# A change to a kernel

A Trainium2 kernel in raw Bass. Each change is traced through the code before it is run; then its result is given, and at the end why.

## The inputs

From the reference program:

~~~python
kernel_name = 'mk_sandwich_d2_jaxref_r8_529ce3'
~~~

The reference program's inputs, by name, type and shape:

~~~text
L0_attn_x: float32 [2, 1024, 128]
L0_attn_w_rms_mix: float32 [128]
L0_attn_w_rms_ffn: float32 [128]
L0_attn_Wg: float32 [128, 128]
L0_attn_bg: float32 [128]
L0_attn_Wv: float32 [128, 128]
L0_attn_bv: float32 [128]
L0_attn_Wd: float32 [128, 128]
L0_attn_bd: float32 [128]
L0_attn_W_gate: float32 [128, 384]
L0_attn_W_up: float32 [128, 384]
L0_attn_W_out: float32 [384, 128]
L0_ffn_Wqkv: float32 [6, 128, 3072]
L0_ffn_q_scale: float32 [6, 64]
L0_ffn_k_scale: float32 [6, 64]
L0_ffn_Wo: float32 [6, 1024, 128]
L0_ffn_ln_g: float32 [6, 128]
L0_ffn_ln_b: float32 [6, 128]
L0_ffn_W1: float32 [6, 128, 682]
L0_ffn_b1: float32 [6, 682]
L0_ffn_W2: float32 [6, 341, 128]
L0_ffn_b2: float32 [6, 128]
L1_attn_W_qkv: float32 [384, 128]
L1_attn_W_out: float32 [128, 128]
L1_ffn_gate_w: float32 [128, 8]
L1_ffn_Wg: float32 [8, 128, 256]
L1_ffn_Wu: float32 [8, 128, 256]
L1_ffn_Wd: float32 [8, 256, 128]
~~~

## The kernel

This version passes the check below. Parts that the changes do not touch are left out, as marked.

~~~python
import concourse.bass as bass
import numpy as np
from concourse import mybir
from contextlib import ExitStack
F32 = mybir.dt.float32
BF16 = mybir.dt.bfloat16
ALU = mybir.AluOpType
ACT = mybir.ActivationFunctionType
AX = mybir.AxisListType
P = 128
B, S, D = 2, 1024, 128
NT = S // P
HALF = 512
NH = S // HALF
DEPTH, HEADS, DH, WIN = 6, 16, 64, 32
PAIRS = HEADS // 2
CH = 4
CB = NT // CH
# ... lines 19 to 22 left out
NE, EI, TOPK = 8, 256, 128
# ... lines 24 to 26 left out
LAYERS = 6
class Flow:
    def __init__(self, ctx, nc, name):
        self.sem = ctx.enter_context(nc.semaphore(name))
        self.used = 0
    def take(self, n=1):
        self.used += n
        return self.used
    def peek(self, n):
        return self.used + n
# ... lines 37 to 40 left out
def mixed_layers_kernel(nc, a, out, stages):
    ctx = ExitStack()
    with ctx:
        def sb(name, shape, dt=F32):
            return ctx.enter_context(nc.sbuf_tensor(name, shape, dt))
        def flow(name):
            return Flow(ctx, nc, name)
        X = sb("X", [P, B * NT, D])
        XT = sb("XT", [P, B, S])
        XN = sb("XN", [P, S])
        YT = sb("YT", [P, S])
        NTOK = sb("NTOK", [P, NT, D])
        XS = sb("XS", [P, S])
        XS1 = sb("XS1", [P, S])
        ident = sb("ident", [P, P])
        identb = sb("identb", [P, P], BF16)
        bandmask = sb("bandmask", [P, 2, 2, 2 * WIN], BF16)
# ... lines 58 to 64 left out
        WQ = sb("WQ", [P, PAIRS * 384])
        WO = sb("WO", [P, PAIRS, D])
# ... lines 67 to 72 left out
        COSL = sb("COSL", [P, NT, 256])
        SINL = sb("SINL", [P, NT, 256])
# ... lines 75 to 77 left out
        XB = sb("XB", [P, CH, 512])
        VS = sb("VS", [P, CH, CB, P])
        SQ = sb("SQ", [P, 2, 8, DH])
        N2 = sb("N2", [P, 2, 8])
        RN = sb("RN", [P, 2, 8])
        R1 = sb("R1", [P, CB, 256])
        R1B = sb("R1B", [P, CB, 256])
        R2 = sb("R2", [P, CB, 256])
        RR = sb("RR", [P, CB, 256])
        QK = sb("QK", [P, 2, CB, 2, P])
        NMX = sb("NMX", [P, 4])
        PB = sb("PB", [P, 2, 4, 2 * WIN])
        PSUMS = sb("PSUMS", [P, 2, 4])
        RO = sb("RO", [P, 2, 4])
# ... lines 92 to 94 left out
        PS = ctx.enter_context(nc.psum_tensor("PS", [P, 8, HALF], F32))
# ... lines 96 to 104 left out
        WOA = BIG[:, 1152:1152 + FA].rearrange("p (j n) -> p j n", j=3)
        PA = BIG[:, 1536:1541]
        bandmask_f32 = BIG[:, 7168:7168 + 3 * KW].rearrange("p (m k) -> p m k", m=3)
        with nc.Block() as block:
# ... lines 109 to 121 left out
            def _(act):
                act.wait_ge(mask_loaded, 16)
                for g in range(4):
                    rows, keys = slice(WIN * g, WIN * g + WIN), slice(WIN * g, WIN * g + 2 * WIN)
# ... lines 126 to 141 left out
        to_tokens = flow("tile_transposed_to_tokens")
# ... lines 143 to 149 left out
        def norm(tokens=None, features=None, rms=False, eps=1e-5, dst=None, scale=None, bias=None,
                 residual=None):
            src = tokens if tokens is not None else (lambda t: bank_tiles(0, t))
            with nc.Block() as block:
# ... lines 154 to 169 left out
                def _(dve):
                    def statistics(tiles):
# ... lines 172 to 179 left out
                        cols = slice(tiles[0], tiles[0] + 4)
                        if rms:
# ... lines 182 to 184 left out
                            nc.vector.scalar_tensor_tensor(ve[:, cols], ms[:, cols], eps, mv[:, cols, 1],
                                                           ALU.add, ALU.add).then_inc(var_in.sem, 1)
# ... lines 187 to 189 left out
                    def normalise(tiles):
                        dve.wait_ge(rstd_in.sem, rstd_in.take())
                        done = ntok_in if dst is not None else res_in
                        for t in tiles:
                            if rms:
                                nc.vector.tensor_scalar(NTOK[:, t, :], src(t), rstd[:, t:t + 1], None,
                                                        ALU.mult).then_inc(done.sem, 1)
# ... lines 197 to 210 left out
                def _(pool):
                    for h in range(NH):
                        cols = slice(4 * h, 4 * h + 4)
# ... lines 214 to 231 left out
        if "A" in stages:
# ... lines 233 to 247 left out
            with nc.Fori(0, B) as b:
                norm(tokens=x_tiles(b), dst=XS[:, :])
                norm(features=XS, rms=True, eps=1e-6, dst=XN[:, :], scale=PA[:, 0:1])
                with nc.Block() as block:
# ... lines 252 to 259 left out
                    def _(act):
                        for h in range(NH):
                            cols = slice(h * HALF, (h + 1) * HALF)
# ... lines 263 to 269 left out
                    def _(dve):
                        for h in range(NH):
                            cols = slice(h * HALF, (h + 1) * HALF)
# ... lines 273 to 276 left out
                            nc.vector.tensor_scalar(SCA[:, cols], SCA[:, cols], 0.998, 0.001,
                                                    ALU.mult, ALU.add).then_inc(scan_in.sem, 1)
# ... lines 279 to 286 left out
                with nc.Block() as block:
                    @block.tensor
                    def _(pe):
                        for h in range(NH):
                            cols = slice(h * HALF, (h + 1) * HALF)
                            for j in range(3):
                                i = 3 * h + j
                                if i >= 2:
                                    pe.wait_ge(hidden_in.sem, hidden_in.peek(i - 1))
# ... lines 296 to 301 left out
                        for h in range(NH):
                            pe.wait_ge(hidden_in.sem, hidden_in.take(3))
                            for j in range(3):
                                mm = nc.tensor.matmul(PS[:, 4 + h, :], WOA[:, j, :],
                                                      HT[:, j, h * HALF:(h + 1) * HALF],
                                                      start=j == 0, stop=j == 2)
                            mm.then_inc(ffn_in.sem, 1)
# ... lines 309 to 317 left out
                    def _(dve):
                        for i in range(3 * NH):
                            h, j = i // 3, i % 3
                            dve.wait_ge(gates_act.sem, gates_act.take())
                            nc.vector.tensor_tensor(GSA[i % 2], PS[:, 2 * (i % 2), :], SGA[:, i % 2, :],
                                                    ALU.mult).then_inc(silu_in.sem, 1)
                            dve.wait_ge(ups_in.sem, ups_in.take())
                            dve.wait_ge(silu_in.sem, silu_in.take())
                            nc.vector.tensor_tensor(HT[:, j, h * HALF:(h + 1) * HALF], GSA[i % 2],
                                                    PS[:, 2 * (i % 2) + 1, :], ALU.mult)\
                                .then_inc(hidden_in.sem, 1)
                        for h in range(NH):
                            dve.wait_ge(ffn_in.sem, ffn_in.take())
                            nc.vector.tensor_tensor(YT[:, h * HALF:(h + 1) * HALF], PS[:, 4 + h, :],
                                                    X1[:, h * HALF:(h + 1) * HALF], ALU.add)
# ... lines 333 to 335 left out
        if "B" in stages:
            XSb = (XS, XS1)
            XBf = XB[:, :, :].rearrange("p c n -> p (c n)")
            VX = XB[:, :, 0:256].rearrange("p c (j n) -> p c j n", j=CB)
            COSk, SINk, R1k = (COSL, COSL1), (SINL, SINL1), (R1, R1B)
            SINs = [t[:, :, :].rearrange("p t (g v d) -> p t g v d", v=2, d=DH // 2) for t in SINk]
            R2s = R2[:, :, :].rearrange("p j (g v d) -> p j g v d", v=2, d=DH // 2)
            RRg = RR[:, :, :].rearrange("p j (g d) -> p (j g) d", d=DH)
            QKg = [QK[:, k, :, :, :].rearrange("p j k (h d) -> p (j k h) d", d=DH) for k in range(2)]
            SLOT = PAIRS * CH
            SLOTS = LAYERS * B
            TOTAL = SLOTS * SLOT
            PQ, TQ, SC, PX, PO = PS[:, 0:2, :], PS[:, 2, :], PS[:, 3:5, :], PS[:, 5, :], PS[:, 6:8, :]
            wq_dma = flow("wqkv_of_pair_dma")
            wq_in = flow("wqkv_of_pair_ready")
            layer_dma = flow("layer_weights_dma")
            layer_pe = flow("layer_weights_ready_for_pe")
            layer_act = flow("layer_weights_ready_for_act")
            layer_dve = flow("layer_weights_ready_for_dve")
            qks_dma = flow("qk_scales_dma")
            qks_in = flow("qk_scales_ready")
            qks_free = flow("qk_scales_used")
            table_in = flow("rotary_tables_scaled")
# ... lines 359 to 365 stand in the diff
            qkt_ps = flow("qk_transposed_in_psum")
# ... lines 367 to 374 stand in the diff
            vp_in = flow("values_and_transposed_probabilities_copied")
            v_in = flow("values_of_chunk_ready")
            vs_dma = flow("shifted_values_dma")
            vs_in = flow("shifted_values_ready")
            o_ps = flow("attention_out_in_psum")
            o_free = flow("attention_out_copied")
            x_in = flow("attention_residual_added")
            x_in_dve = flow("attention_residual_written")
            shift_in = flow("shifted_half_ready")
            xn_in = flow("normalised_half_ready")
            wo_in = flow("projected_half_in_psum")
# ... lines 386 to 391 left out
            xs_in = flow("shifted_layer_output_ready")
# ... lines 393 to 408 left out
            def make_tables(vec, l):
                for k, (dst, src) in enumerate(((COSk[l % 2], COS0), (SINk[l % 2], SIN0))):
                    vec.tensor_tensor(dst[:, :, :], src[:, :, :],
                                      QKS[:, k, :].unsqueeze(1).to_broadcast([P, NT, 256]), ALU.mult)\
                        .then_inc(table_in.sem, 1)
# ... lines 414 to 423 left out
            def there(m):
                return 0 <= m < TOTAL
            def where(m):
                return m // SLOT // B, m // SLOT % B, m % SLOT // CH, m % CH
# ... lines 428 to 435 left out
            WOUT, TOKS, FEAT, DOWN = (6, 7), (2, 5), (6, 7), (5, 3)
            def tokens_of(h):
                return [(t, PS[:, TOKS[h], (t % 4) * P:(t % 4 + 1) * P]) for t in range(4 * h, 4 * h + 4)]
            with nc.Block() as block:
                @block.sync
                def _(sp):
# ... lines 442 to 452 left out
                    sp.sem_inc(wq_in.sem, PAIRS)
                    sp.sem_inc(xs_in.sem, 4)
                    for g in range(-1, TOTAL + 3):
                        l, b, pair, c = where(g + 1)
                        loading = there(g) and where(g)[1] == B - 1 and g % CH == CH - 1 and where(g)[0] + 1 < LAYERS
                        if loading:
                            sp.wait_ge(wq_dma.sem, wq_dma.take(16))
                            sp.sem_inc(wq_in.sem, 1)
                        if there(g + 1):
                            sp.wait_ge(v_in.sem, v_in.take())
                            sp.dma_start(VS[WIN:P, c, :, :], VX[0:P - WIN, c, :, :]).then_inc(vs_dma.sem, 16)
# ... lines 464 to 466 left out
                            else:
                                o = (c - 1) * 512 + P
                                last = XBf[P - WIN:P, o:o + 768].rearrange("p (j n) -> p j n", j=2)
                                sp.dma_start(VS[0:WIN, c, :, :], last[:, :, 0:P]).then_inc(vs_dma.sem, 16)
                            sp.wait_ge(vs_dma.sem, vs_dma.take(32))
                            sp.sem_inc(vs_in.sem, 1)
                            if b == B - 1 and c == CH - 1 and l + 1 < LAYERS:
                                cols = slice(pair * 384, (pair + 1) * 384)
                                sp.dma_start(WQ[:, cols], a["wqkv"][l + 1, :, cols]).then_inc(wq_dma.sem, 16)
                        if g % (B * SLOT) == 6 and 1 <= g // (B * SLOT) < LAYERS - 1:
                            sp.wait_ge(qks_free.sem, qks_free.take())
                            load_scales(g // (B * SLOT) + 1)
                        if g % (B * SLOT) == 12:
                            sp.wait_ge(layer_dma.sem, layer_dma.take(4 * 16))
                            for f in (layer_pe, layer_act, layer_dve):
                                sp.sem_inc(f.sem, 1)
                            if g // (B * SLOT) < LAYERS - 1:
                                sp.wait_ge(qks_dma.sem, qks_dma.take(16))
                                sp.sem_inc(qks_in.sem, 1)
                        ffn = feed_forward_at(g)
                        if ffn and ffn[1] == B - 1 and ffn[0] + 1 < LAYERS:
                            sp.wait_ge(ffn_sp.sem, ffn_sp.take())
                            load_layer(ffn[0] + 1)
                    for f in (wq_dma, v_in, vs_dma, qks_free, layer_dma, qks_dma, ffn_sp):
                        f.settle(sp)
                @block.tensor
                def _(pe):
                    def feed_forward(l, b, g):
                        def project(h, heads):
                            for hp in heads:
                                mm = nc.tensor.matmul(PS[:, WOUT[h], :], WO[:, hp, :],
                                                      OTS[:, hp, h * HALF:(h + 1) * HALF],
                                                      start=hp == 0, stop=hp == PAIRS - 1)
                            if hp == PAIRS - 1:
                                mm.then_inc(wo_in.sem, 1)
                        def to_token_major(h):
# ... lines 503 to 505 left out
                            tr.then_inc(to_tokens.sem, 1)
                        def to_feature_major(h):
                            for t in range(4):
                                pe.wait_ge(ntok_in.sem, ntok_in.take())
                                tr = nc.tensor.transpose(PS[:, FEAT[h], t * P:(t + 1) * P],
                                                         NTOK[:, 4 * h + t, :], ident[:, :])
                            tr.then_inc(nfeat_in.sem, 1)
# ... lines 513 to 519 stand in the diff
                            if i >= 2:
                                used = i - 1 if i < 4 else i - 4
                                pe.wait_ge(gelu_free.sem, gelu_free.peek(used))
                            gate, up = GU[i % 2]
                            nc.tensor.matmul(gate[0:w, :], W1[:, FI + j * P:FI + j * P + w],
                                             XN[:, cols], start=True, stop=True).then_inc(gate_in.sem, 1)
                            nc.tensor.matmul(up[0:w, :], W1[:, j * P:j * P + w],
                                             XN[:, cols], start=True, stop=True).then_inc(up_in.sem, 1)
                        def down(h):
                            pe.wait_ge(gelu_free.sem, gelu_free.take(3))
                            for j, w in enumerate(FJ):
                                mm = nc.tensor.matmul(PS[:, DOWN[h], :], W2[0:w, j, :],
                                                      HB[0:w, j, h * HALF:(h + 1) * HALF],
                                                      start=j == 0, stop=j == 2)
                            mm.then_inc(wo_in.sem, 1)
# ... lines 535 to 550 left out
                        down(1)
                    def step(g):
                        values, probs, ffn = there(g + 1), there(g - 2), feed_forward_at(g)
                        if there(g):
                            pe.wait_ge(qk_in.sem, qk_in.take())
                            for k in range(2):
                                for j in range(CB):
# ... lines 558 to 565 stand in the diff
                            for h in range(2):
                                last = nc.tensor.transpose(
                                    PX[:, 256 + h * P:256 + (h + 1) * P],
                                    PB[:, g % 2, 2 * h:2 * h + 2, :].rearrange("p t k -> p (t k)"),
                                    ident[:, :])
                        if values:
                            l, b, pair, c = where(g + 1)
                            for j in range(CB):
                                t0 = (CB * c + j) * P
                                last = nc.tensor.matmul(PX[:, j * P:(j + 1) * P], XSb[b][:, t0:t0 + P],
                                                        WQ[:, pair * 384 + 256:(pair + 1) * 384],
                                                        start=True, stop=True)
                        if values or probs:
# ... lines 579 to 596 stand in the diff
                                        rows = slice(DH * h, DH * h + DH)
                                        t0 = window_start(c, w, t)
                                        mm = nc.tensor.matmul(
                                            SC[WIN * w:WIN * w + WIN, h, DH * t:DH * t + DH],
                                            QKT[rows, 0, WIN + t0:2 * WIN + t0],
# ... lines 602 to 651 stand in the diff
                def _(act):
                    def feed_forward(l, b):
                        def shift(h):
                            act.wait_ge(x_in.sem, x_in.take())
                            first = 1 if h == 0 else 0
                            nc.scalar.activation(
                                YT[D // 2:P, h * HALF + first:(h + 1) * HALF],
                                XT[D // 2:P, b, h * HALF - 1 + first:(h + 1) * HALF - 1],
                                ACT.Copy).then_inc(shift_in.sem, 1)
# ... lines 661 to 670 left out
                        def shift_out(h):
                            act.wait_ge(xo_in.sem, xo_in.take())
                            first = 1 if h == 0 else 0
                            nc.scalar.activation(
                                XSb[b][D // 2:P, h * HALF + first:(h + 1) * HALF],
                                XT[D // 2:P, b, h * HALF - 1 + first:(h + 1) * HALF - 1],
                                ACT.Copy).then_inc(xs_in.sem, 1)
# ... lines 678 to 683 left out
                            gelu(i)
                        affine(1)
                        for i in range(3, 6):
                            gelu(i)
                        if l + 1 < LAYERS:
                            for h in range(NH):
# ... lines 690 to 710 stand in the diff
                            nc.scalar.activation(
                                OTS[:, pair, c * CB * P:(c + 1) * CB * P]
# ... lines 713 to 718 stand in the diff
                                for t in range(2):
                                    u = 2 * h + t
                                    ex = nc.scalar.activation(PB[:, g % 2, u, :],
# ... lines 722 to 728 stand in the diff
                        step(g)
                    for f in (proj_in, qkt_ps, vp_ps, o_ps, nmx_in, layer_act, x_in, nfeat_in, gate_in, xo_in):
                        f.settle(act)
                @block.vector
                def _(dve):
                    def feed_forward(l, b):
                        def residual(h):
                            dve.wait_ge(wo_in.sem, wo_in.take())
                            cols = slice(h * HALF, (h + 1) * HALF)
                            nc.vector.tensor_tensor(XT[:, b, cols], XT[:, b, cols], PS[:, WOUT[h], :], ALU.add)\
                                .then_inc(x_in_dve.sem, 1)
                            dve.wait_ge(x_in_dve.sem, x_in_dve.take())
                            dve.sem_inc(x_in.sem, 1)
                            nc.vector.tensor_copy(YT[0:D // 2, cols], XT[0:D // 2, b, cols])\
                                .then_inc(shift_in.sem, 1)
                        def statistics(h):
                            dve.wait_ge(to_tokens.sem, to_tokens.take())
# ... lines 746 to 751 left out
                            nc.vector.tensor_scalar(ve[:, 4 * h:4 * h + 4], mv[:, 4 * h:4 * h + 4, 1],
                                                    1e-5, None, ALU.add).then_inc(var_in.sem, 1)
                        def normalise(h):
                            dve.wait_ge(rstd_in.sem, rstd_in.take())
                            for t, tile in tokens_of(h):
                                nc.vector.tensor_scalar(NTOK[:, t, :], tile, mv[:, t, 0:1],
                                                        rstd[:, t:t + 1], ALU.subtract, ALU.mult)\
                                    .then_inc(ntok_in.sem, 1)
                        def gated(i):
# ... lines 761 to 763 left out
                            nc.vector.scalar_tensor_tensor(
                                HB[0:w, j, h * HALF:(h + 1) * HALF], GU[i % 2][1][0:w, :],
                                PL[0:w, 2 + j:3 + j], GL[i % 2][0:w, :], ALU.add, ALU.mult)\
                                .then_inc(gelu_free.sem, 1)
                        def add_out(h):
                            dve.wait_ge(wo_in.sem, wo_in.take())
                            cols = slice(h * HALF, (h + 1) * HALF)
                            nc.vector.scalar_tensor_tensor(XT[:, b, cols], PS[:, DOWN[h], :], PL[:, 8:9],
                                                           XT[:, b, cols], ALU.add, ALU.add)\
                                .then_inc(xo_dve.sem, 1)
                            dve.wait_ge(xo_dve.sem, xo_dve.take())
                            if l + 1 < LAYERS:
                                dve.sem_inc(xo_in.sem, 1)
                            if h == NH - 1:
                                dve.sem_inc(ffn_pe.sem, 1)
                                if b == B - 1 and l + 1 < LAYERS:
                                    dve.sem_inc(ffn_sp.sem, 1)
                            if l + 1 < LAYERS:
                                nc.vector.tensor_copy(XSb[b][0:D // 2, cols], XT[0:D // 2, b, cols])\
                                    .then_inc(xs_in.sem, 1)
                        if b == 0:
                            dve.wait_ge(layer_dve.sem, layer_dve.take())
# ... lines 786 to 791 left out
                        gated(1)
                        normalise(1)
                        for i in range(2, 4):
                            gated(i)
                        add_out(0)
                        gated(4)
# ... lines 798 to 855 stand in the diff
                def _(pool):
                    def feed_forward(l, b):
                        for h in range(NH):
                            pool.wait_ge(var_in.sem, var_in.take())
                            nc.gpsimd.tensor_tensor(rstd[:, 4 * h:4 * h + 4], ve[:, 4 * h:4 * h + 4],
                                                    minus_half[:, 0:4], ALU.pow).then_inc(rstd_in.sem, 1)
                        if b == 0 and l + 1 < LAYERS:
                            pool.wait_ge(qks_in.sem, qks_in.take())
                            make_tables(nc.gpsimd, l + 1)
# ... lines 865 to 872 stand in the diff
                            nc.gpsimd.tensor_tensor(RN[:, g % 2, :], N2[:, g % 2, :], minus_half[:, :],
                                                    ALU.pow)
                        if feed_forward_at(g):
                            feed_forward(*feed_forward_at(g))
                    for g in range(-3, TOTAL + 3):
                        step(g)
                    for f in (rot_in, n2_in, var_in, qks_in):
                        f.settle(pool)
            with nc.Fori(0, B) as b:
                with nc.Block() as block:
                    @block.scalar
                    def _(act):
                        nc.scalar.activation(YT[:, :], XT[:, :, :].rearrange("p b s -> p (b s)")
                                             [:, bass.ds(b * S, S)], ACT.Copy)
                norm(features=YT, residual=x_batch(b))
        if "C" in stages:
            WC = BIG[:, 0:384]
# ... lines 890 to 905 left out
            CMASK = SQ[:, 0, :, :].rearrange("p g d -> p (g d)").rearrange("p (j n) -> p j n", n=P)
            VM = [r[:, :, :].rearrange("p a b -> p (a b)").rearrange("p (j n) -> p j n", n=P)
# ... lines 908 to 953 left out
            with nc.Fori(0, B) as b:
                norm(tokens=x_tiles(b), dst=XN[:, :])
                with nc.Block() as block:
                    @block.tensor
                    def _(pe):
                        for h in range(NH):
                            mm = nc.tensor.matmul(PS[:, h, :], WC[:, 256:384], XN[:, h * HALF:(h + 1) * HALF],
                                                  start=True, stop=True)
                        mm.then_inc(k_ps.sem, 1)
                        for t in range(NT):
                            if t >= 2:
                                pe.wait_ge(qv_free.sem, qv_free.peek(t - 1))
# ... lines 966 to 997 left out
                    def _(dve):
# ... lines 999 to 1003 left out
                        nc.vector.tensor_reduce(qh, SQ8, AX.X, ALU.max).then_inc(qs_in.sem, 1)
# ... lines 1005 to 1013 left out
                        nc.vector.tensor_tensor_scan(ZR, ONES, KE, 0.0, ALU.mult, ALU.add).then_inc(z_in.sem, 1)
# ... lines 1015 to 1028 left out
                        nc.vector.tensor_scalar(XS[:, :], ZR, 1e-9, None, ALU.add).then_inc(z_in.sem, 1)
# ... lines 1030 to 1039 left out
                with nc.Block() as block:
                    @block.tensor
                    def _(pe):
                        for t in range(NT + 1):
# ... lines 1044 to 1046 left out
                            for pair in range(2):
                                if 0 <= t - 1 < NT:
                                    pe.wait_ge(a_in.sem, a_in.take())
                                if t < NT:
                                    for g in (2 * pair, 2 * pair + 1):
                                        mm = nc.tensor.matmul(
# ... lines 1053 to 1056 left out
                            if 0 <= t - 1 < NT:
# ... lines 1058 to 1062 left out
                                for j in range(4):
                                    for g in range(4):
                                        rows = slice(32 * g, 32 * g + 32)
                                        mm = nc.tensor.matmul(PS[rows, 5, 0:P], VM[(t - 1) % 2][:, j, rows],
# ... lines 1067 to 1153 left out
        if "D" in stages:
            WGU = BIG[:, 0:NE * 2 * EI]
            WD = BIG[:, 4096:4096 + NE * 2 * D]
            GW = BIG[:, 6144:6144 + NE]
# ... lines 1158 to 1171 left out
            ONEHOT_T = COSL[:, 4:8, :].rearrange("p a b -> p (a b)")
# ... lines 1173 to 1176 left out
            SGD, GSD, HD, HTD = SQ[:, 0, 0:4, :].rearrange("p a b -> p (a b)"), R1[:, 0, :], \
# ... lines 1178 to 1219 left out
            with nc.Fori(0, B) as b:
                norm(tokens=x_tiles(b), dst=XN[:, :])
                with nc.Block() as block:
                    @block.tensor
                    def _(pe):
                        for t in range(NT):
                            mm = nc.tensor.matmul(PS[:, 0, NE * t:NE * t + NE], XN[:, t * P:(t + 1) * P], GW,
# ... lines 1227 to 1296 left out
            with nc.Fori(0, B) as b:
# ... lines 1298 to 1321 left out
                with nc.Block() as block:
                    @block.tensor
                    def _(pe):
                        def step(n, i):
                            now, coming = 0 <= n, 0 <= n + 1 < NE
                            if coming:
                                pe.wait_ge(hot_in.sem, hot_in.take())
                                for t in range(NT):
                                    mm = nc.tensor.matmul(
# ... lines 1331 to 1512 left out
~~~

## The check

Each version is built for the chip and then run in the instruction-level simulator with its race detector on. The run must end, and the outputs must be finite and agree with the reference within bounds. A version can fail by a data race, a semaphore race, a deadlock, NaN or inf, wrong values, a read of memory that it has not written, or a refusal by the build. The simulator fills memory that was never written with NaN and refuses most reads of bytes that still belong to an earlier tile.

## Change 1, to the kernel above

~~~diff
--- before.py
+++ after.py
@@ -359,7 +359,6 @@
             proj_in = flow("qkv_in_psum")
             rot_in = flow("rotation_products_ready")
             sq_in = flow("squares_ready")
-            pq_free = flow("qkv_banks_read")
             n2_in = flow("square_norms_ready")
             rr_in = flow("rotated_and_rnorm_ready")
             qk_in = flow("rotated_scaled_ready")
@@ -367,8 +366,7 @@
             qkt_in = flow("qk_feature_major_ready")
             sc_in = flow("head_scores_in_psum")
             nmx_in = flow("head_max_ready")
-            p_in = flow("probabilities_ready")
-            sc_free = flow("score_banks_read")
+            sc_free = flow("probabilities_ready_and_score_banks_read")
             ro_in = flow("softmax_sums_inverted")
             pn_in = flow("probabilities_normalised")
             vp_ps = flow("values_and_transposed_probabilities_in_psum")
@@ -513,7 +511,7 @@
                         def gate_and_up(i):
                             h, j = i // 3, i % 3
                             cols, w = slice(h * HALF, (h + 1) * HALF), FJ[j]
-                            if i == 0 and g + 3 < TOTAL:
+                            if i == 0 and there(g):
                                 pe.wait_ge(sc_free.sem, sc_free.peek(1))
                             if j == 0:
                                 pe.wait_ge(xn_in.sem, xn_in.take())
@@ -558,8 +556,52 @@
                                     tr = nc.tensor.transpose(TQ[:, (2 * k + j) * P:(2 * k + j + 1) * P],
                                                              QK[:, g % 2, j, k, :], ident[:, :])
                             tr.then_inc(qkt_ps.sem, 1)
+                        if there(g + 3):
+                            l, b, pair, c = where(g + 3)
+                            if g + 3 > 1:
+                                pe.wait_ge(rot_in.sem, g + 2)
+                            if g + 3 > 0 and (g + 3) % SLOT == 0:
+                                pe.wait_ge(xs_in.sem, xs_in.take(4))
+                            if b == 0 and c == 0:
+                                pe.wait_ge(wq_in.sem, wq_in.take())
+                            for j in range(CB):
+                                t0 = (CB * c + j) * P
+                                mm = nc.tensor.matmul(PQ[:, (g + 3) % 2, j * 256:(j + 1) * 256],
+                                                      XSb[b][:, t0:t0 + P],
+                                                      WQ[:, pair * 384:pair * 384 + 256],
+                                                      start=True, stop=True)
+                            mm.then_inc(proj_in.sem, 1)
+                        if there(g) or there(g - 3):
+                            pe.wait_ge(vp_in.sem, vp_in.take())
+                        if there(g):
+                            pe.sem_inc(v_in.sem, 1)
+                        if there(g - 3):
+                            c = (g - 3) % CH
+                            if g - 3 > 0:
+                                pe.wait_ge(o_free.sem, o_free.take())
+                            for w in range(4):
+                                for t in range(2):
+                                    for h in range(2):
+                                        keys = slice(2 * WIN * t, 2 * WIN * t + 2 * WIN)
+                                        vals = VX if w % 2 else VS
+                                        cols = 256 + P * h + WIN * w
+                                        mm = nc.tensor.matmul(
+                                            PO[DH * h:DH * h + DH, t, WIN * w:WIN * w + WIN],
+                                            vals[keys, c, w // 2, DH * h:DH * h + DH],
+                                            XB[keys, g % CH, cols:cols + WIN],
+                                            start=True, stop=True)
+                            mm.then_inc(o_ps.sem, 1)
                         if feed_forward_at(g - 1):
                             pe.wait_ge(ffn_pe.sem, ffn_pe.take())
+                        if there(g):
+                            c = g % CH
+                            if g > 0:
+                                pe.wait_ge(sc_free.sem, sc_free.take())
+                            for h in range(2):
+                                nc.tensor.matmul(
+                                    SC[:, h, 0:P], identb[:, :],
+                                    bandmask[:, 0 if c == 0 else 1, :, :].rearrange("p t k -> p (t k)"),
+                                    start=True, stop=False)
                         if probs:
                             pe.wait_ge(vs_in.sem, vs_in.take())
                             pe.wait_ge(pn_in.sem, pn_in.take())
@@ -579,18 +621,7 @@
                             last.then_inc(vp_ps.sem, 1)
                         if there(g):
                             c = g % CH
-                            masks_early = g > 0 and g + 2 < TOTAL
-                            if masks_early:
-                                pe.wait_ge(sc_free.sem, sc_free.take())
-                            else:
-                                pe.wait_ge(qkt_in.sem, qkt_in.take())
-                            for h in range(2):
-                                nc.tensor.matmul(
-                                    SC[:, h, 0:P], identb[:, :],
-                                    bandmask[:, 0 if c == 0 else 1, :, :].rearrange("p t k -> p (t k)"),
-                                    start=True, stop=False)
-                            if masks_early:
-                                pe.wait_ge(qkt_in.sem, qkt_in.take())
+                            pe.wait_ge(qkt_in.sem, qkt_in.take())
                             for t in range(2):
                                 for w in range(4):
                                     for h in range(2):
@@ -602,50 +633,18 @@
                                             QKT[rows, 1, t0:t0 + 2 * WIN],
                                             start=False, stop=t == 1)
                             mm.then_inc(sc_in.sem, 1)
-                        if there(g + 3):
-                            l, b, pair, c = where(g + 3)
-                            if g + 3 > 1:
-                                pe.wait_ge(pq_free.sem, pq_free.take())
-                            if g + 3 > 0 and (g + 3) % SLOT == 0:
-                                pe.wait_ge(xs_in.sem, xs_in.take(4))
-                            if b == 0 and c == 0:
-                                pe.wait_ge(wq_in.sem, wq_in.take())
-                            for j in range(CB):
-                                t0 = (CB * c + j) * P
-                                mm = nc.tensor.matmul(PQ[:, (g + 3) % 2, j * 256:(j + 1) * 256],
-                                                      XSb[b][:, t0:t0 + P],
-                                                      WQ[:, pair * 384:pair * 384 + 256],
-                                                      start=True, stop=True)
-                            mm.then_inc(proj_in.sem, 1)
-                        if values or probs:
-                            pe.wait_ge(vp_in.sem, vp_in.take())
-                        if values:
-                            pe.sem_inc(v_in.sem, 1)
-                        if probs and g - 2 > 0 or ffn:
-                            pe.wait_ge(o_free.sem, o_free.take())
                         if ffn:
+                            pe.wait_ge(vp_in.sem, vp_in.peek(1))
+                            pe.wait_ge(o_free.sem, o_free.peek(1))
                             feed_forward(*ffn, g)
-                        if probs:
-                            c = (g - 2) % CH
-                            for w in range(4):
-                                for t in range(2):
-                                    for h in range(2):
-                                        keys = slice(2 * WIN * t, 2 * WIN * t + 2 * WIN)
-                                        vals = VX if w % 2 else VS
-                                        cols = 256 + P * h + WIN * w
-                                        mm = nc.tensor.matmul(
-                                            PO[DH * h:DH * h + DH, t, WIN * w:WIN * w + WIN],
-                                            vals[keys, c, w // 2, DH * h:DH * h + DH],
-                                            XB[keys, (g + 1) % CH, cols:cols + WIN],
-                                            start=True, stop=True)
-                            mm.then_inc(o_ps.sem, 1)
                     def settle():
-                        for f in (qk_in, vs_in, pn_in, sc_free, qkt_in, pq_free, xs_in, wq_in, vp_in, o_free,
+                        for f in (qk_in, vs_in, pn_in, sc_free, qkt_in, xs_in, wq_in, vp_in, o_free,
                                   layer_pe, shift_in, ntok_in, xn_in, gelu_free, ffn_pe):
                             f.settle(pe)
                     for g in range(-3, TOTAL + 3):
                         step(g)
-                    pe.wait_ge(pq_free.sem, pq_free.take(2))
+                    pe.wait_ge(sc_free.sem, sc_free.take())
+                    pe.wait_ge(o_free.sem, o_free.take())
                     pe.wait_ge(ffn_pe.sem, ffn_pe.take())
                     settle()
                 @block.scalar
@@ -690,21 +689,12 @@
                                 shift_out(h)
                     def step(g):
                         values, probs = there(g + 1), there(g - 2)
-                        if there(g + 2):
-                            act.wait_ge(proj_in.sem, proj_in.take())
-                            nc.scalar.activation(SQ[:, g % 2, :, :].rearrange("p g d -> p (g d)"),
-                                                 PQ[:, g % 2, :], ACT.Square).then_inc(sq_in.sem, 1)
                         if there(g):
                             c = g % CH
                             act.wait_ge(qkt_ps.sem, qkt_ps.take())
                             nc.scalar.activation(
                                 QKT[:, :, WIN + c * CB * P:WIN + (c + 1) * CB * P],
                                 TQ.rearrange("p (k s) -> p k s", k=2), ACT.Copy).then_inc(qkt_in.sem, 1)
-                        if values or probs:
-                            cols = slice(0 if values else 256, 512 if probs else 256)
-                            act.wait_ge(vp_ps.sem, vp_ps.take())
-                            nc.scalar.activation(XB[:, (g + 1) % CH, cols], PX[:, cols], ACT.Copy)\
-                                .then_inc(vp_in.sem, 1)
                         if there(g - 3):
                             l, b, pair, c = where(g - 3)
                             act.wait_ge(o_ps.sem, o_ps.take())
@@ -713,6 +703,15 @@
                                 .rearrange("p (j t q) -> p t j q", j=CB, t=2),
                                 PO[:, :, 0:P].rearrange("p t (j q) -> p t j q", j=CB), ACT.Copy)\
                                 .then_inc(o_free.sem, 1)
+                        if there(g + 3):
+                            act.wait_ge(proj_in.sem, proj_in.take())
+                            nc.scalar.activation(SQ[:, (g + 3) % 2, :, :].rearrange("p g d -> p (g d)"),
+                                                 PQ[:, (g + 3) % 2, :], ACT.Square).then_inc(sq_in.sem, 1)
+                        if values or probs:
+                            cols = slice(0 if values else 256, 512 if probs else 256)
+                            act.wait_ge(vp_ps.sem, vp_ps.take())
+                            nc.scalar.activation(XB[:, (g + 1) % CH, cols], PX[:, cols], ACT.Copy)\
+                                .then_inc(vp_in.sem, 1)
                         if there(g):
                             act.wait_ge(nmx_in.sem, nmx_in.take())
                             for h in range(2):
@@ -722,7 +721,7 @@
                                                               SC[:, h, DH * t:DH * t + DH], ACT.Exp,
                                                               bias=NMX[:, u:u + 1],
                                                               accum_out=PSUMS[:, g % 2, u:u + 1])
-                            ex.then_inc(sc_free.sem if g + 3 < TOTAL else p_in.sem, 1)
+                            ex.then_inc(sc_free.sem, 1)
                         if feed_forward_at(g):
                             feed_forward(*feed_forward_at(g))
                     for g in range(-3, TOTAL + 3):
@@ -798,58 +797,53 @@
                         gated(5)
                         add_out(1)
                     def step(g):
-                        if there(g):
+                        if there(g + 2):
+                            l, b, pair, c = where(g + 2)
+                            t = slice(CB * c, CB * c + CB)
+                            qk = PQ[:, g % 2, :].rearrange("p (j n) -> p j n", j=CB)
+                            qk5 = qk.rearrange("p j (g v d) -> p j g v d", v=2, d=DH // 2)
+                            dve.wait_ge(sq_in.sem, sq_in.take())
+                            nc.vector.tensor_reduce(N2[:, g % 2, :], SQ[:, g % 2, :, :], AX.X, ALU.add)\
+                                .then_inc(n2_in.sem, 1)
+                            if (g + 2) % (B * SLOT) == 0:
+                                dve.wait_ge(table_in.sem, table_in.take(2))
+                            nc.vector.tensor_tensor(R1k[g % 2][:, :, :], qk, COSk[l % 2][:, t, :], ALU.mult)
+                        if there(g - 2):
+                            k = g % 2
+                            dve.wait_ge(ro_in.sem, ro_in.take())
+                            nc.vector.tensor_tensor(
+                                PB[:, k, :, :], PB[:, k, :, :],
+                                RO[:, k, :].unsqueeze(2).to_broadcast([P, 4, 2 * WIN]), ALU.mult)\
+                                .then_inc(pn_in.sem, 1)
+                        if there(g + 1):
                             dve.wait_ge(rr_in.sem, rr_in.take())
-                            nc.vector.scalar_tensor_tensor(QKg[g % 2], RN[:, g % 2, :].unsqueeze(2)
-                                                           .to_broadcast([P, 8, DH]), 1e12, RRg,
-                                                           ALU.min, ALU.mult)\
-                                .then_inc(qk_in.sem, 1)
-                        if there(g + 1):
-                            l, b, pair, c = where(g + 1)
-                            t = slice(CB * c, CB * c + CB)
-                            qk5 = PQ[:, (g + 1) % 2, :].rearrange("p (j g v d) -> p j g v d", j=CB, v=2,
-                                                                  d=DH // 2)
+                        if there(g + 2):
                             nc.vector.tensor_tensor(
                                 R2s[:, :, :, :, :].rearrange("p j g v d -> p (j g) v d"),
                                 qk5[:, :, :, ::-1, :].rearrange("p j g v d -> p (j g) v d"),
                                 SINs[l % 2][:, t, :, :, :].rearrange("p j g v d -> p (j g) v d"), ALU.mult)\
                                 .then_inc(rot_in.sem, 1)
-                        if there(g + 2):
-                            dve.wait_ge(sq_in.sem, sq_in.take())
-                            nc.vector.tensor_reduce(N2[:, g % 2, :], SQ[:, g % 2, :, :], AX.X, ALU.add)\
-                                .then_inc(n2_in.sem, 1)
-                        k = (g - 1) % 2
+                        if there(g + 1):
+                            k = (g + 1) % 2
+                            nc.vector.scalar_tensor_tensor(QKg[k], RN[:, k, :].unsqueeze(2)
+                                                           .to_broadcast([P, 8, DH]), 1e12, RRg,
+                                                           ALU.min, ALU.mult)\
+                                .then_inc(qk_in.sem, 1)
                         if there(g - 1):
-                            if g + 2 >= TOTAL:
-                                dve.wait_ge(p_in.sem, p_in.take())
+                            k = (g - 1) % 2
+                            dve.wait_ge(sc_free.sem, g)
                             nc.vector.reciprocal(RO[:, k, :], PSUMS[:, k, :]).then_inc(ro_in.sem, 1)
-                        if there(g + 2):
-                            l, b, pair, c = where(g + 2)
-                            if (g + 2) % (B * SLOT) == 0:
-                                dve.wait_ge(table_in.sem, table_in.take(2))
-                                if 0 < l < LAYERS - 1:
-                                    dve.sem_inc(qks_free.sem, 1)
-                            t = slice(CB * c, CB * c + CB)
-                            nc.vector.tensor_tensor(R1k[g % 2][:, :, :],
-                                                    PQ[:, g % 2, :].rearrange("p (j n) -> p j n", j=CB),
-                                                    COSk[l % 2][:, t, :], ALU.mult)
                         if there(g):
                             dve.wait_ge(sc_in.sem, sc_in.take())
                             nc.vector.tensor_reduce(
                                 NMX[:, :].rearrange("p (h t) -> p h t", h=2),
                                 SC[:, :, 0:P].rearrange("p h (t k) -> p h t k", t=2),
                                 AX.X, ALU.max, negate=True).then_inc(nmx_in.sem, 1)
-                        if there(g - 1):
-                            dve.wait_ge(ro_in.sem, ro_in.take())
-                            nc.vector.tensor_tensor(
-                                PB[:, k, :, :], PB[:, k, :, :],
-                                RO[:, k, :].unsqueeze(2).to_broadcast([P, 4, 2 * WIN]), ALU.mult)\
-                                .then_inc(pn_in.sem, 1)
                         if feed_forward_at(g):
                             feed_forward(*feed_forward_at(g))
                     for g in range(-3, TOTAL + 3):
                         step(g)
-                    for f in (rr_in, table_in, sq_in, p_in, sc_in, ro_in, layer_dve, wo_in, x_in_dve, to_tokens,
+                    for f in (rr_in, table_in, sq_in, sc_in, ro_in, layer_dve, wo_in, x_in_dve, to_tokens,
                               stats_in, aggr_in, rstd_in, gelu_in, up_in, xo_dve):
                         f.settle(dve)
                 @block.gpsimd
@@ -865,8 +859,10 @@
                     def step(g):
                         if there(g + 1):
                             pool.wait_ge(rot_in.sem, rot_in.take())
-                            pool.sem_inc(pq_free.sem, 1)
-                            nc.gpsimd.tensor_tensor(RR[:, :, :], R1k[(g + 1) % 2][:, :, :], R2[:, :, :], ALU.add)\
+                            if g + 1 > 0:
+                                pool.wait_ge(qk_in.sem, g + 1)
+                            nc.gpsimd.tensor_tensor(RR[:, :, :], R1k[(g + 1) % 2][:, :, :], R2[:, :, :],
+                                                    ALU.add)\
                                 .then_inc(rr_in.sem, 1)
                         if there(g + 2):
                             pool.wait_ge(n2_in.sem, n2_in.take())
~~~

### Trace

1. Hunks in the diff's order.
   - Flows: `pq_free` and `p_in` go; `sc_free` now counts every chunk.
   - `gate_and_up`: its `sc_free` peek is gated by `there(g)`.
   - PE `step`: the projection (PQ, banks 0-1), the `vp_in` wait with the `v_in` increment, and the PO matmuls (banks 6-7, now for chunk g-3) move up. The masks (SC, banks 3-4) move before the PX work. The feed-forward waits become `vp_in.peek(1)` and `o_free.peek(1)`. The PE tail takes `sc_free` and `o_free`.
   - ACT: Square now serves chunk g+3 and follows the PO copy. Exp always increments `sc_free`.
   - DVE `step` is reordered. R1 and the table wait move to the front, and the block around the table wait is rewritten.
   - Pool: the `pq_free` increment goes, and a wait on `qk_in` comes.

   Constants: SLOT = 8*4 = 32, B*SLOT = 64, TOTAL = 384.

2. PQ reuse. Does the projection of chunk g+3 overwrite a bank that is still being read? PE now runs `pe.wait_ge(rot_in.sem, g + 2)`, which means chunks 0..g+1 have their R2 products. Chunk g+1 is the previous user of bank (g+3)%2. On DVE its R1 product precedes its R2 product, and both follow the `sq_in` wait, so Square has also read the bank. At g = -1 the wait is 1 and covers chunk 0. At g = 380 it is 382 and covers chunk 381. This closes.

3. SQ, R1, R2, RR, RN and N2.
   - SQ[(g+3)%2] is rewritten after that projection, hence after the reduction of chunk g+1.
   - R1k[g%2] at DVE step g follows the step g-1 wait for `rr_in` of chunk g, its last reader.
   - R2 for chunk g+2 follows `dve.wait_ge(rr_in.sem, rr_in.take())` for chunk g+1.
   - RR for chunk g+1 follows `pool.wait_ge(qk_in.sem, g + 1)`, so chunks 0..g have been multiplied. The same wait covers the RN rewrite later in the Pool step.
   - N2[g%2] was read by Pool before its `rr_in` of chunk g, which DVE has met.

   No unordered pair appears among these.

4. QK and TQ. DVE step g writes QK[(g+1)%2], whose previous reader is the PE transpose of chunk g-1. DVE has waited on `sq_in` of chunk g+2, which follows the projection issued at PE step g-1 after those transposes. The Trainium skill's TensorE page says matmuls complete in program order, so the transposes are done. TQ is guarded by `qkt_in` of the preceding step.

5. XB, VS and PO. At step g the PO matmuls read slot (g-3)%4, which equals (g+1)%4, the slot that ACT overwrites in the same step. ACT first takes `o_ps` for chunk g-3, then copies PX, so the overwrite is ordered. The shift DMA into VS for chunk g+1 needs `v_in`, which PE increments at step g+1 after `vp_in` of that copy, so it too follows. VS of chunk g-3 was covered by `vs_in` at PE step g-1 (count g-2). `vp_in`: increments at g = -1..385 are 387, takes at g = 0..386 are 387. `o_free` is taken for g-3 = 1..383 plus once at the tail, 384 against 384 copies.

6. SC, PB and PSUMS. Masks at step g wait for `sc_free` at g, so exp of chunk g-1 is done; the tail take brings the total to 384. DVE waits `sc_free` at g before the reciprocal of chunk g-1. PB[g%2] is transposed by PE before `sc_in` of step g, and exp of chunk g waits on `nmx_in`, which follows `sc_in`. The feed-forward peeks come to the counts for chunk g-3 in PO and for the current PX copy. Banks 5 and 3 stay behind `ffn_pe`, which precedes the masks and the PX writes. The FFN pieces that used 6-7 are consumed before `down(1)`, if the left-out GU lists use them at all.

7. Cross-engine cycles in the steady loop. At step g PE needs `qk_in` of chunk g and `rot_in` of g+1, both from DVE step g-1. DVE step g needs Square of chunk g+2 from ACT step g-1, `rr_in` of chunk g+1 from Pool step g, and `sc_free` from ACT step g-1. Pool step g needs only DVE step g-1 products. ACT step g needs PE step g, whose `pn_in` comes from the front of DVE step g. The ordering has no loop of its own.

8. Waits and increments that went with removed blocks. `pq_free` and `p_in` lose producers and consumers together, and both names leave the settle lists. The old R1 block also held `if 0 < l < LAYERS - 1:` with `dve.sem_inc(qks_free.sem, 1)`. The new block is only `if (g + 2) % (B * SLOT) == 0:` followed by the `table_in` wait. Is `qks_free` still consumed? On SP, `if g % (B * SLOT) == 6 and 1 <= g // (B * SLOT) < LAYERS - 1:` still runs `sp.wait_ge(qks_free.sem, qks_free.take())`.

9. Could another line supply it? SP waits at g = 70, 134, 198 and 262, four takes. The old DVE increments ran for l = 1, 2, 3, 4, also four. The passing code's waits therefore matched exactly the increments now removed, and no added line increments `qks_free`. An unseen extra producer is not needed by the old counts. The first target is 1, and the semaphore stays at 0.

10. Following the stall. SP at g = 70 has issued the shift for chunk 71, then stops at `qks_free >= 1` before `load_scales(2)`. From there no `v_in` is taken, so VS of chunk 72 is never loaded and `vs_in` stops at 72. PE takes its 73rd `vs_in` at step 74 and stops there, before `vp_ps`. ACT, DVE and Pool then starve in turn. Nothing later can raise `qks_free`, so the stop holds on every schedule.

11. Weighing. The reordered buffers are held by printed waits in steps 2 to 6, and no earlier race was found for chunks before 70. The lost `qks_free` increment is certain. The forecast is a deadlock, with SP waiting for the rotary scales to be released in layer 1.

Verdict before the run: it deadlocks (chance of passing: 3 in 100).

### Result

The version deadlocked.

~~~text
DeadlockException: Deadlock detected!
simulate(): machine quiescent with 30 timeline(s) still parked — deadlock:
  core 0 I-1384: parked on SemWait { wait: SyncWait { sync_type: semaphore, id: 129, ant_name: Some("qk_scales_used"), wait_mode: sem_ge_imm, wait_value: Some(1), wait_reg: None }, receive_overhead_ns: 0 }
  core 0 I-25422: parked on SemWait { wait: SyncWait { sync_type: semaphore, id: 144, ant_name: Some("values_and_transposed_probabilities_in_psum"), wait_mode: sem_ge_imm, wait_value: Some(76), wait_reg: None }, receive_overhead_ns: 8 }
  core 0 I-30763: parked on SemWait { wait: SyncWait { sync_type: semaphore, id: 139, ant_name: Some("head_scores_in_psum"), wait_mode: sem_ge_imm, wait_value: Some(75), wait_reg: None }, receive_overhead_ns: 7 }
[cut]
~~~

## Trying a fix

Steps 8 to 10 hold: I-1384 is SP's first `qk_scales_used` wait, for 1; 76 and 75 are step 74's waits on ACT and DVE. The message is cut. Restore the increment. Likely also short: `vp_in.peek(1)` at g = 386 asks 388 of 387.

~~~diff
--- before.py
+++ after.py
@@ -635,5 +635,6 @@
                             mm.then_inc(sc_in.sem, 1)
                         if ffn:
-                            pe.wait_ge(vp_in.sem, vp_in.peek(1))
+                            if values or probs:
+                                pe.wait_ge(vp_in.sem, vp_in.peek(1))
                             pe.wait_ge(o_free.sem, o_free.peek(1))
                             feed_forward(*ffn, g)
@@ -808,4 +809,6 @@
                             if (g + 2) % (B * SLOT) == 0:
                                 dve.wait_ge(table_in.sem, table_in.take(2))
+                                if 0 < l < LAYERS - 1:
+                                    dve.sem_inc(qks_free.sem, 1)
                             nc.vector.tensor_tensor(R1k[g % 2][:, :, :], qk, COSk[l % 2][:, t, :], ALU.mult)
                         if there(g - 2):
~~~

The increment follows the `table_in` wait, so both tables are scaled before SP reloads the scales; four increments meet four takes. The PE tail's `ffn_pe` take suggests a feed-forward at g = 386, where ACT copies no PX. The new guard skips only that wait, and the step's earlier take already covers all 387 copies. Hidden risks are the left-out bank lists in `GU` and a race at the last chunks; neither shows in the printed waits. Chance of passing: 86 in 100.

The patched version passed the check.

The run confirms that the restored increment frees SP and that the patched version ends with right outputs; it was not run on a chip. The patch cures the fault and gives up none of the reordering. The `vp_in` guard was not tested alone, so its need is not proven: a feed-forward at g = 386 was inferred from the tail's `ffn_pe` take, since `feed_forward_at` is left out. No other printed place needs mending.

## Why change 1 failed

The deciding rule comes from the code: a wait needs increments that reach its value. Before the change, `dve.sem_inc(qks_free.sem, 1)` fired for l = 1 to 4 and met SP's four takes. A `peek` obeys the same rule where its producer's guard is false. A chip would hang too; the Trainium skill's page on debugging hangs names unsatisfiable semaphore waits as a usual cause.

The trace in hindsight. The forecast was right. Steps 8 to 10 decided it, and their first target of 1 and their counts of 72 and 73 agree with the message.

Step 6 is likely false: "The feed-forward peeks come to the counts for chunk g-3 in PO and for the current PX copy". At g = 386 neither `values` nor `probs` holds, so there is no PX copy, and a peek there asks for 388 against 387, although step 5 had both 387s. That a feed-forward falls there rests on the left-out `feed_forward_at`; the feed-forward needs the `o_free` of chunk 383, which comes only in ACT step 386.

Step 4 is false at g = 382: "DVE has waited on `sq_in` of chunk g+2". Chunk 384 does not exist; `sc_in` of chunk 381, taken in DVE step 381, orders that write.

Step 7 is false in "Pool step g needs only DVE step g-1 products". Under `if there(g + 2):` Pool step g also runs `pool.wait_ge(n2_in.sem, n2_in.take())`, and the reduction of chunk g+2 comes from DVE step g. DVE issues it before its `rr_in` wait, so no loop forms and the step's conclusion stands.

Step 5 is incomplete on XB: slot (g-3)%4 holds the values, while the PO matmuls read the probabilities from slot g%4 (`XB[keys, g % CH, cols:cols + WIN]`). ACT wrote those in step g-1, which the `vp_in` take covers, and overwrites them only in step g+3, after a later `o_ps`. The step's conclusion stands.

The first result settles that no other producer of `qks_free` reached 1. Step 6's bank use by the left-out `GU` was a guess; the pass of the patched version shows no race there.

To carry over. When a reordering rewrites a block, list every increment inside the old block and find each one again in the new code, or see that its waits went with it. For each `peek` or `take`, compare its value with the total of increments at each trip, above all at the first and last trips, where the producer's guard may be false.
